# A change to a kernel

A Trainium2 kernel in raw Bass. Each change is traced through the code before it is run; then its result is given, and at the end why.

## The kernel

This version passes the check below. Parts that the changes do not touch are left out, as marked.

~~~python
def build_program(nc, A, out):
    import concourse.bass as bass
    from concourse import mybir
    from concourse.alu_op_type import AluOpType as ALU
    from contextlib import ExitStack
    import numpy as np
    F32, F32R, BF16 = mybir.dt.float32, mybir.dt.float32r, mybir.dt.bfloat16
    I32, U32 = mybir.dt.int32, mybir.dt.uint32
    ACT = mybir.ActivationFunctionType
    AX = mybir.AxisListType
    P = 128
    T, B, D = A["x"].shape
    ROWS = T * B
    NT = ROWS // P
    NJ = B // P
    MC = D // P
    HS = A["L0_attn_q_weight"].shape[1]
    HD = D // HS
    CB, CK, _ = A["ctx_1024"].shape
    HX = 16
    DK = A["L0_xattn_Wq"].shape[1] // HX
    HK = HX * CK
    NC = HX * DK // P
    E = A["L0_ffn_Ws"].shape[1]
    CAP = ROWS // E
    F = A["L0_ffn_W1"].shape[2]
    FC = F // P
    NH = CAP // P
# ... lines 29 to 34 stand in the diff
    out_rows = out.rearrange("t (j p) d -> p (t j) d", p=P)
    out_flat = out.rearrange("t b d -> (t b) d")
    xn3_dram = nc.dram_tensor("xn3_rows", (ROWS, D), F32, kind="Internal").ap()
    xn3_tiles = xn3_dram.rearrange("(i p) d -> p i d", p=P)
    ctx_rows = A["ctx_1024"].rearrange("b k d -> (b k) d").rearrange("(a p) d -> p a d", p=P)
    chunked = lambda w: w.rearrange("(c p) n -> p c n", p=P)
    wq_s = chunked(A["L0_attn_q_weight"].rearrange("m h d -> m (h d)"))
    wv_s = chunked(A["L0_attn_v_weight"].rearrange("m h d -> m (h d)"))
    ow_s = chunked(A["L0_attn_out_w"])
    class At:
# ... lines 45 to 49 left out
        def within(self, count):
            return not isinstance(self.n, int) or 0 <= self.n < count
# ... lines 52 to 60 left out
    def wait(eng, sem, value):
        if isinstance(value, int) and value <= 0:
            return
        eng.wait_ge(sem, value)
    class Order:
        def __init__(self, eng, sem):
            self.eng, self.sem, self.base, self.k = eng, sem, 0, 0
        def __call__(self, ins):
            self.k += 1
            ins.then_inc(self.sem, 1)
            self.eng.wait_ge(self.sem, self.base + self.k)
        def enter(self, i, links):
            self.before, self.links = self.base + self.k, links
            self.base, self.k = self.before + i * links, 0
        def leave(self, rounds):
            assert self.k == self.links, f"{self.k} links in the loop's body"
            self.base, self.k = self.before + rounds * self.links, 0
    ctx = ExitStack()
    with ctx:
        sem = lambda name: ctx.enter_context(nc.semaphore(name))
        def region(tensors, stack=None):
            got = [(stack or ctx).enter_context(nc.sbuf_tensor(n, s, d)) for n, s, d in tensors]
            return got if len(got) > 1 else got[0]
# ... lines 84 to 93 left out
        ident, mask16 = region([("ident", [P, P], F32), ("mask16", [P, P], F32)])
        blk_ones, blk_tri = region([("blk_ones", [P, P], BF16), ("blk_tri", [P, P], BF16)])
        ones_row = region([("ones_row", [33, P], F32R)])
        neg_half = region([("neg_half", [P, NT], F32)])
        eps_col = region([("eps_col", [P, 1], F32)])
        bias_cols, b1_cols = region([("bias_cols", [P, 3 * NC], F32), ("b1_cols", [P, E * FC], F32)])
        bo_bc, ws_sb, bs_bc = region([("bo_bc", [P, D], F32), ("ws_sb", [P, MC, E], F32), ("bs_bc", [P, E], F32)])
        stats, mv, rstd = region([("stats", [P, NT, 6], F32), ("mv", [P, NT, 2], F32), ("rstd", [P, NT], F32)])
        nmean = region([("nmean", [P, NT], F32)])
# ... lines 103 to 109 stand in the diff
        (X,), (onehot, iota_rep, xg) = overlay(
            [("X", [P, NT, D], F32)],
            [("onehot", [P, 2, P, NT], BF16), ("iota_rep", [P, P, NT], BF16), ("xg", [P, 2, NH, D], F32)])
        (bias_row,), (h_hi, h_lo) = overlay(
            [("bias_row", [33, CB, HK], F32R)],
            [("h_hi", [P, FC, CAP], F32R), ("h_lo", [P, FC, CAP], F32R)])
        (G_hi, G_lo), (W1s, W2s) = overlay(
            [("G_hi", [P, CB, MC, HK], F32R), ("G_lo", [P, CB, MC, HK], F32R)],
            [("W1s", [P, 4, MC, F], F32), ("W2s", [P, 4, FC, D], F32)])
        (H_hi, H_lo), attn, (W1_hi, W1_lo, W2_hi, W2_lo) = overlay(
# ... lines 120 to 129 left out
            [("W1_hi", [P, 2, MC, F], F32R), ("W1_lo", [P, 2, MC, F], F32R),
             ("W2_hi", [P, 2, FC, D], F32R), ("W2_lo", [P, 2, FC, D], F32R)])
        (xn1, xnT, q, dif0, sq, acc, wqa, wva, owa, owT, Nw, MTs, dist, ex, den, rden, Wk, ctx_sb,
         bias_raw, b1_raw, ones_raw, bq_wide, outb_bc, Wq) = attn
        dif = [dif0[:], Wq[:].rearrange("p a n -> p (a n)")[:, 0:NP * D].rearrange("p (a n) -> p a n", a=NP)]
        (WqT, mixT, gap, ctxT, Wv, Wo), late, ffn = overlay(
            [("WqT", [P, NC, D], F32), ("mixT", [P, MC, T, P], F32), ("gap", [P, 2 * D], F32),
             ("ctxT", [P, MC, CB * CK], F32), ("Wv", [P, MC, HK], F32),
             ("Wo", [P, NC, D], F32)],
            [("prob", [P, 2, HX, CK], F32), ("xn2", [P, 2, D], F32), ("xT_hi", [P, 2, MC, P], F32R),
# ... lines 140 to 153 stand in the diff
        ld = {n: sem(f"ld_{n}") for n in ("cols", "ctx", "wqa", "attw", "outb", "small", "wq", "wk", "wv")}
        xn3_stored = sem("xn3_stored")
        x2_stored = sem("x2_stored")
        ident_ready, consts_ready, ones_ready = sem("ident_ready"), sem("consts_ready"), sem("ones_ready")
        pool_order, dve_order, act_order = sem("pool_order"), sem("dve_order"), sem("act_order")
        full = [sem(f"full{b}") for b in range(8)]
        cols_ready, ctxT_ready, owT_ready, MT_ready, Nw_ready = (
            sem(n) for n in ("cols_ready", "ctxT_ready", "owT_ready", "MT_ready", "Nw_ready"))
        WqT_ready, bq_wide_ready, kv_zero, kv_ready = (
            sem(n) for n in ("WqT_ready", "bq_wide_ready", "kv_zero", "kv_ready"))
        G_hi_ready, G_ready, brow_hi_ready, brow_ready = (
            sem(n) for n in ("G_hi_ready", "G_ready", "brow_hi_ready", "brow_ready"))
        H_hi_ready, H_ready = sem("H_hi_ready"), sem("H_ready")
        var1_ready, rstd1_ready, xn1_ready, xnT_ready, q_ready = (
            sem(n) for n in ("var1_ready", "rstd1_ready", "xn1_ready", "xnT_ready", "q_ready"))
        dif_ready, sq_ready, dist_ready, ex_ready, weighted, summed, scaled, mixed, mixT_ready = (
            sem(n) for n in ("dif_ready", "sq_ready", "dist_ready", "ex_ready", "weighted", "summed", "scaled",
                             "mixed", "mixT_ready"))
        xb_ready, x1_ready, var2_ready, rstd2_ready = (
            sem(n) for n in ("xb_ready", "x1_ready", "var2_ready", "rstd2_ready"))
# ... lines 174 to 206 left out
        def bank_free(what):
# ... lines 208 to 210 left out
            return banks[b]
        def bank_full(eng, what):
            b, n, _ = where[what]
            eng.wait_ge(full[b], n + 1)
            return banks[b]
# ... lines 216 to 219 left out
        raw = lambda ap: ap.bitcast(F32)
        def bias_load(eng, k, name):
            eng.dma_start(bias_raw[k * NC:(k + 1) * NC, :], A[name].rearrange("(c p) -> c p", p=P)).then_inc(ld["cols"], 16)
        def row_broadcast(ap, n):
            return ap.rearrange("(a n) -> a n", a=1).to_broadcast([P, n])
        def sp_part1(sp):
            def load_x(j):
                sp.dma_start(X[:, j::NJ, :], x_rows[:, j::NJ, :]).then_inc(ld_x[j], 16)
            load_x(0)
            sp.dma_start(wqa[:], wq_s).then_inc(ld["wqa"], 16)
            load_x(1)
            sp.dma_start(ctx_sb[:], ctx_rows).then_inc(ld["ctx"], 16)
            sp.dma_start(owa[:], ow_s).then_inc(ld["attw"], 16)
            sp.dma_start(wva[:], wv_s).then_inc(ld["attw"], 16)
            sp.dma_start(Wq[:], chunked(A["L0_xattn_Wq"])).then_inc(ld["wq"], 16)
            sp.dma_start(Wk[:], chunked(A["L0_xattn_Wk"])).then_inc(ld["wk"], 16)
            load_x(2)
            load_x(3)
            sp.dma_start(Wv[:], chunked(A["L0_xattn_Wv"])).then_inc(ld["wv"], 16)
            sp.dma_start(Wo[:], chunked(A["L0_xattn_Wo"])).then_inc(xn3_stored, 16)
        def pool_constants(pool, order):
# ... lines 241 to 244 left out
            g.affine_select(out=ident[:], in_=ident[:], compare_op=ALU.not_equal, fill=1.0, base=0,
                            pattern=[[-1, P]], channel_multiplier=1).then_inc(ident_ready, 1)
        def pool_tables(pool, order):
# ... lines 248 to 250 left out
            order(g.affine_select(out=m16, in_=m16, compare_op=ALU.is_ge, fill=0.0, base=0,
                                  pattern=[[-HD, P // HD], [0, HD]], channel_multiplier=1))
            order(g.affine_select(out=m16, in_=m16, compare_op=ALU.is_ge, fill=0.0, base=HD - 1,
                                  pattern=[[HD, P // HD], [0, HD]], channel_multiplier=-1))
            order(g.memset(blk_ones[:], 1.0))
            b16 = blk_ones[:].rearrange("p (a n) -> p a n", n=NT)
            order(g.affine_select(out=b16, in_=b16, compare_op=ALU.is_ge, fill=0.0, base=0,
                                  pattern=[[-NT, E], [0, NT]], channel_multiplier=1))
            order(g.affine_select(out=b16, in_=b16, compare_op=ALU.is_ge, fill=0.0, base=NT - 1,
                                  pattern=[[NT, E], [0, NT]], channel_multiplier=-1))
            order(g.affine_select(out=blk_tri[:], in_=blk_ones[:], compare_op=ALU.is_gt, fill=0.0, base=0,
                                  pattern=[[1, P]], channel_multiplier=-1))
# ... lines 263 to 270 stand in the diff
            def inverse_std(tiles, var_ready, n, done):
                pool.wait_ge(var_ready, n)
                order(g.tensor_scalar(rstd[:, tiles], mv[:, tiles, 1], EPS, None, ALU.add))
                k = len(range(*tiles.indices(NT)))
                order(g.tensor_tensor(rstd[:, tiles], rstd[:, tiles], neg_half[:, 0:k], ALU.pow))
                order(g.tensor_tensor(nmean[:, tiles], mv[:, tiles, 0], rstd[:, tiles], ALU.mult))
                g.tensor_scalar(nmean[:, tiles], nmean[:, tiles], -1.0, None, ALU.mult).then_inc(done, 1)
# ... lines 278 to 281 left out
            for s in range(NJ):
                if s >= 1:
                    pool.wait_ge(scaled, s)
                    g.tensor_tensor(acc[:], acc[:], q[:, (s - 1) % 2], ALU.add).then_inc(mixed, 1)
# ... lines 286 to 288 left out
                g.tensor_tensor(X[:, s::NJ, :], X[:, s::NJ, :],
                                outb_bc[:].unsqueeze(1).to_broadcast([P, T, D]), ALU.add).then_inc(xb_ready, 1)
# ... lines 291 to 296 left out
        def pair_sums(eng, w, order):
            order(eng.tensor_tensor(acc[:, 0:2, :], w[:, 0:2, :], w[:, 3:5, :], ALU.add))
            order(eng.tensor_tensor(acc[:, 2:4, :], w[:, 1:3, :], w[:, 3:5, :], ALU.add))
            order(eng.tensor_tensor(acc[:, 1:3, :], acc[:, 1:3, :], w[:, 0:3:2, :], ALU.subtract))
            return eng.tensor_tensor(acc[:, 0:4:3, :], acc[:, 0:4:3, :], w[:, 5:6, :].to_broadcast([P, 2, D]), ALU.add)
        def act_part1(act, order):
# ... lines 303 to 311 left out
            def xnT_evac(j):
                for m in range(MC):
                    ps = bank_full(act, f"T{j}{m}")
                    a.activation(xnT[:, m], v3(ps[:], T), ACT.Copy).then_inc(xnT_ready, 1)
            def q_evac(j, *halves):
                if j >= 2:
                    act.wait_ge(mixed, j - 1)
                for m in halves or range(2):
                    ps = bank_full(act, f"q{j}{m}")
                    a.activation(q[:, j % 2, 2 * m:2 * m + 2], v3(ps[:], 2), ACT.Copy).then_inc(q_ready, 1)
            def WqT_evac(k):
                ps = bank_full(act, f"WqT{k}")
                a.activation(WqT[:, 2 * k:2 * k + 2], v3(ps[:], 2), ACT.Copy).then_inc(WqT_ready, 1)
# ... lines 325 to 334 left out
            def G_evac(c):
                for m in range(MC):
                    ps = bank_full(act, f"G{c}{m}")
                    a.activation(G_hi[:, :, m, c * P:(c + 1) * P], v3(ps[:], CB), ACT.Copy,
                                 scale=DK ** -0.5).then_inc(G_hi_ready, 1)
                ps = bank_full(act, f"brow{c}")
                a.activation(bias_row[:, :, c * P:(c + 1) * P], v3(ps[0:33, :], CB), ACT.Copy,
# ... lines 342 to 345 left out
            act.dma_start(b1_raw[:], A["L0_ffn_b1"].rearrange("e (c p) -> (e c) p", p=P)).then_inc(ld["cols"], 16)
            act.dma_start(outb_bc[:], row_broadcast(A["L0_attn_out_b"], D)).then_inc(ld["outb"], 16)
            act.dma_start(bo_bc[:], row_broadcast(A["L0_xattn_bo"], D)).then_inc(ld["small"], 16)
            act.dma_start(bs_bc[:], row_broadcast(A["L0_ffn_bs"], E)).then_inc(ld["small"], 16)
            act.dma_start(ws_sb[:], chunked(A["L0_ffn_Ws"])).then_inc(ld["small"], 16)
# ... lines 351 to 353 left out
            a.activation(ctxT[:], v3(ps[:], MC), ACT.Copy).then_inc(ctxT_ready, 1)
# ... lines 355 to 357 left out
            a.activation(owT[:], v3(ps[:], MC), ACT.Copy).then_inc(owT_ready, 1)
            ps = bank_full(act, "cols")
            a.activation(bias_cols[:], ps[:, 0:3 * NC], ACT.Copy).then_inc(cols_ready, 1)
            a.activation(b1_cols[:], ps[:, 32:32 + E * FC], ACT.Copy).then_inc(cols_ready, 1)
            WqT_evac(0)
            ps = bank_full(act, "N")
            a.activation(Nw[:], v3(ps[:], MC), ACT.Copy).then_inc(Nw_ready, 1)
            for k in range(1, NC // 2):
                WqT_evac(k)
            for s in range(NJ + 1):
# ... lines 368 to 387 left out
                if s >= 1:
                    for m in range(MC):
                        ps = bank_full(act, f"M{s - 1}{m}")
                        a.activation(mixT[:, m], v3(ps[:], T), ACT.Copy).then_inc(mixT_ready, 1)
# ... lines 392 to 395 left out
        def dve_part1(dve, order):
            v = nc.vector
            def statistics(j, var_ready):
                for t in range(T):
                    ins = v.bn_stats(stats[:, t * NJ + j, :], X[:, t * NJ + j, :])
                order(ins)
                for t in range(T):
                    ins = v.bn_aggr(mv[:, t * NJ + j, :], stats[:, t * NJ + j, :])
                ins.then_inc(var_ready, 1)
            def low_parts(c):
                for m in range(MC):
# ... lines 407 to 409 left out
                    v.scalar_tensor_tensor(out=G_lo[:, :, m, s], in0=v3(ps[:], CB), scalar=DK ** -0.5,
                                           in1=raw(G_hi[:, :, m, s]), op0=ALU.mult, op1=ALU.subtract).then_inc(G_ready, 1)
# ... lines 412 to 414 left out
                v.scalar_tensor_tensor(out=row, in0=v3(ps[32:33, :], CB), scalar=DK ** -0.5,
                                       in1=raw(row), op0=ALU.mult, op1=ALU.subtract).then_inc(brow_ready, 1)
            def add_residual(j):
                dve.wait_ge(xb_ready, j + 1)
                for m in range(2):
                    ps = bank_full(dve, f"y{j}{m}")
                    rows = X[:, 2 * m * NJ + j:(2 * m + 1) * NJ + j + 1:NJ, :]
                    v.tensor_tensor(rows, v3(ps[:], 2), rows, ALU.add).then_inc(x1_ready, 1)
                dve.wait_ge(x1_ready, 2 * (j + 1))
                statistics(j, var2_ready)
            def scale(j):
                dve.wait_ge(summed, j + 1)
                v.tensor_tensor(by_head(acc[:]), by_head(acc[:]),
                                rden[:].rearrange("p a h -> p (a h)").unsqueeze(2).to_broadcast([P, T * HS, HD]),
                                ALU.mult).then_inc(scaled, 1)
            by_head = lambda ap: ap.rearrange("p a (h d) -> p (a h) d", d=HD)
            for j in range(2):
                dve.wait_ge(ld_x[j], 16)
# ... lines 433 to 439 stand in the diff
            dve.wait_ge(cols_ready, 1)
            v.tensor_copy(bq_wide[:], bias_cols[:, 0:NC].unsqueeze(2).to_broadcast([P, NC, 33])).then_inc(bq_wide_ready, 1)
            for s in range(NJ + 1):
                if s < NJ:
                    Q, w = q[:, s % 2], dif[s % 2]
                    dve.wait_ge(q_ready, 2 * (s + 1))
                    if s == 1:
                        dve.wait_ge(WqT_ready, NC // 2)
                    v.tensor_tensor(w[:, 0:3], Q[:, 1:4], Q[:, 0:3], ALU.subtract)
                    v.tensor_tensor(w[:, 3:5], Q[:, 2:4], Q[:, 0:2], ALU.subtract)
                    v.tensor_tensor(w[:, 5:6], Q[:, 3:4], Q[:, 0:1], ALU.subtract).then_inc(dif_ready, 1)
# ... lines 451 to 455 left out
                if s == NJ:
                    dve.wait_ge(scaled, NJ)
                    v.tensor_tensor(acc[:], acc[:], q[:, (NJ - 1) % 2], ALU.add).then_inc(mixed, 1)
                if s < NJ:
# ... lines 460 to 462 left out
                    v.tensor_reduce(dist[:].rearrange("p a h -> p (a h)"),
                                    sq[:].rearrange("p a (h d) -> p (a h) d", d=HD), AX.X, ALU.add).then_inc(dist_ready, 1)
# ... lines 465 to 468 left out
                    v.tensor_tensor(den[:, 0:2], ex[:, 0:2], ex[:, 3:5], ALU.add)
                    order(v.tensor_tensor(den[:, 2:4], ex[:, 1:3], ex[:, 3:5], ALU.add))
                    order(v.tensor_tensor(den[:, 1:3], den[:, 1:3], ex[:, 0:3:2], ALU.add))
                    order(v.tensor_tensor(den[:, 0:4:3], den[:, 0:4:3], ex[:, 5:6].to_broadcast([P, 2, HS]), ALU.add))
                    order(v.tensor_scalar(den[:], den[:], 1.0, None, ALU.add))
                    order(v.reciprocal(rden[:], den[:]))
                    order(v.tensor_scalar(rden[:, 2:4], rden[:, 2:4], -1.0, None, ALU.mult))
                    v.tensor_tensor(by_head(w), by_head(w),
                                    ex[:].rearrange("p a h -> p (a h)").unsqueeze(2).to_broadcast([P, NP * HS, HD]),
                                    ALU.mult).then_inc(weighted, 1)
# ... lines 479 to 594 left out
        LEAD_T, LEAD, LAG = 3, 2, 1
# ... lines 596 to 598 left out
        def run_steps(eng, step, order=None, links=0, before_0=None):
# ... lines 600 to 614 left out
        def pe_H(pe):
            t = nc.tensor
            pe.wait_ge(ld["wv"], 16)
            pe.wait_ge(xn3_stored, 16)
# ... lines 619 to 630 left out
        def act_H(act):
            a = nc.scalar
            for c in range(NC):
# ... lines 634 to 640 left out
                for m in range(2):
                    ps = bank_full(act, f"H{c}{m}")
                    a.activation(H_hi[:, 2 * m:2 * m + 2, c], v3(ps[:], 2), ACT.Copy).then_inc(H_hi_ready, 1)
        def dve_H(dve):
            for c in range(NC):
                for m in range(2):
                    ps = bank_full(dve, f"H{c}{m}")
                    dve.wait_ge(H_hi_ready, 2 * c + m + 1)
                    nc.vector.tensor_tensor(H_lo[:, 2 * m:2 * m + 2, c], v3(ps[:], 2), raw(H_hi[:, 2 * m:2 * m + 2, c]),
                                            ALU.subtract).then_inc(H_ready, 1)
        xn2_ready, xT_full, xT_hi_ready, xT_ready = (sem(n) for n in ("xn2_ready", "xT_full", "xT_hi_ready", "xT_ready"))
        scores_full, max_ready, shifted, exp_ready, rsum_ready, prob_ready = (
            sem(n) for n in ("scores_full", "max_ready", "shifted", "exp_ready", "rsum_ready", "prob_ready"))
        PT_full, PT_hi_ready, PT_ready = sem("PT_full"), sem("PT_hi_ready"), sem("PT_ready")
        x1b_ready, out_full, x2_ready, var3_ready, rstd3_ready, xn3_ready = (
            sem(n) for n in ("x1b_ready", "out_full", "x2_ready", "var3_ready", "rstd3_ready", "xn3_ready"))
        xn3T_full, xn3T_ready, logits_full = sem("xn3T_full"), sem("xn3T_ready"), sem("logits_full")
# ... lines 658 to 662 left out
        def pe_step(pe, k):
            t = nc.tensor
            nxt, new, cur, old = k + LEAD_T, k + LEAD, k, k + (-LAG)
# ... lines 666 to 696 left out
            if old.within(NT):
                s, n = old.slot, old.n
                pe.wait_ge(xn3_ready, n + 1)
                if nxt.within(NT):
                    pe.wait_ge(xT_ready, nxt.n + 1)
# ... lines 702 to 704 left out
            if cur.within(NT):
# ... lines 706 to 712 left out
                mm.then_inc(out_full, 1)
            if old.within(NT):
# ... lines 715 to 719 left out
                mm.then_inc(logits_full, 1)
        def act_step(act, k):
            a = nc.scalar
            nxt, new, cur, old = k + LEAD_T, k + LEAD, k, k + (-LAG)
            if nxt.within(NT):
                s, n = nxt.slot, nxt.n
                wait(act, xT_full, n - 1)
                a.activation(xn2[:, s], X[:, n, :], ACT.Identity, bias=nmean[:, bass.ds(n, 1)],
                             scale=rstd[:, bass.ds(n, 1)]).then_inc(xn2_ready, 1)
            if cur.within(NT):
                s, n = cur.slot, cur.n
                for g in range(2):
                    act.wait_ge(PT_full, 2 * n + g + 1)
                    a.activation(PT_hi[:, s, 4 * g:4 * g + 4], v3(banks[4 + g][:], 4), ACT.Copy).then_inc(PT_hi_ready, 1)
            if nxt.within(NT):
# ... lines 735 to 737 left out
                a.activation(xT_hi[:, s], v3(banks[6][:, 0:D], MC), ACT.Copy).then_inc(xT_hi_ready, 1)
            if old.within(NT):
                s, n = old.slot, old.n
                act.wait_ge(xn3T_full, n + 1)
                a.activation(xn3T[:, s], v3(banks[6][:, 0:D], MC), ACT.Copy).then_inc(xn3T_ready, 1)
# ... lines 743 to 746 left out
        def pool_step(pool, k, order):
            g = nc.gpsimd
            nxt, old, normed = k + LEAD_T, k + (-LAG), k + 1
# ... lines 750 to 754 left out
            if normed.within(NT):
                s, n = normed.slot, normed.n
                pool.wait_ge(rsum_ready, n + 1)
                g.tensor_tensor(prob[:, s], prob[:, s], rsum[:, s].unsqueeze(2).to_broadcast([P, HX, CK]),
                                ALU.mult).then_inc(prob_ready, 1)
            if nxt.within(NT):
                n = nxt.n
                pool.wait_ge(xn2_ready, n + 1)
                g.tensor_tensor(X[:, n, :], X[:, n, :], bo_bc[:], ALU.add).then_inc(x1b_ready, 1)
        def dve_step(dve, k, order):
            v = nc.vector
            nxt, new, cur, old, normed = k + LEAD_T, k + LEAD, k, k + (-LAG), k + 1
            if old.within(NT):
                s, n = old.slot, old.n
                dve.wait_ge(out_full, n + 1)
                dve.wait_ge(x1b_ready, n + 1)
                v.tensor_tensor(X[:, n, :], banks[7][:, 0:D], X[:, n, :], ALU.add).then_inc(x2_ready, 1)
# ... lines 772 to 775 left out
            if old.within(NT):
                last = v.bn_stats(stats3[:, s], X[:, n, :])
            if old.within(NT) or normed.within(NT):
                order(last)
            if normed.within(NT):
                v.reciprocal(rsum[:, normed.slot], sums[:, normed.slot]).then_inc(rsum_ready, 1)
            if old.within(NT):
                v.bn_aggr(mv3[:, s], stats3[:, s]).then_inc(var3_ready, 1)
            if cur.within(NT):
                s, n = cur.slot, cur.n
                for g in range(2):
                    dve.wait_ge(PT_hi_ready, 2 * n + g + 1)
                    c = slice(4 * g, 4 * g + 4)
                    v.tensor_tensor(PT_lo[:, s, c], v3(banks[4 + g][:], 4), raw(PT_hi[:, s, c]),
                                    ALU.subtract).then_inc(PT_ready, 1)
            if old.within(NT):
                s, n = old.slot, old.n
                dve.wait_ge(rstd3_ready, n + 1)
                dve.wait_ge(xn3_stored, 16 * n + 16)
                v.tensor_scalar(xn3[:, s], X[:, n, :], mv3[:, s, 0:1], rstd3[:, s:s + 1],
                                ALU.subtract, ALU.mult).then_inc(xn3_ready, 1)
            if nxt.within(NT):
                s, n = nxt.slot, nxt.n
                dve.wait_ge(xT_hi_ready, n + 1)
                v.tensor_tensor(xT_lo[:, s], v3(banks[6][:, 0:D], MC), raw(xT_hi[:, s]), ALU.subtract).then_inc(xT_ready, 1)
            if new.within(NT):
# ... lines 802 to 808 left out
                for g in range(2):
# ... lines 810 to 812 left out
                    ins = v.tensor_tensor(prob[:, s, hs], ps, mx[:, s, hs].unsqueeze(2).to_broadcast([P, 8, CK]),
                                          ALU.subtract)
                ins.then_inc(shifted, 1)
        def sp_part2(sp):
            for n in range(NT):
                sp.wait_ge(xn3_ready, n + 1)
                sp.wait_ge(xn3_stored, 16 * n + 16)
                sp.dma_start(xn3_tiles[:, n, :], xn3[:, n % 2]).then_inc(xn3_stored, 16)
                if n % NJ == NJ - 1:
                    sp.wait_ge(x2_ready, n + 1)
                    sp.dma_start(out_rows[:, n - NJ + 1:n + 1, :], X[:, n - NJ + 1:n + 1, :]).then_inc(x2_stored, 16)
        def pe_part2(pe):
# ... lines 825 to 827 left out
            pe.wait_ge(ones_ready, 1)
# ... lines 829 to 839 left out
        def pool_part2(pool, order):
            pool.wait_ge(ld["small"], 48)
            run_steps(pool, lambda k: pool_step(pool, k, order), order, NJ)
        logits_ready, shifted3, exp3_ready, probs_ready, keysT_full, count_full, count_ready, trial_ready = (
            sem(n) for n in ("logits_ready", "shifted3", "exp3_ready", "probs_ready", "keysT_full", "count_full",
                             "count_ready", "trial_ready"))
# ... lines 846 to 852 stand in the diff
            order(v.tensor_tensor(logits[:], v3(banks[6][:, D:D + NT * E], NT),
                                  bs_bc[:].unsqueeze(1).to_broadcast([P, NT, E]), ALU.add))
            order(v.tensor_reduce(rowmax[:], logits[:], AX.X, ALU.max))
            v.tensor_tensor(logits[:], logits[:], rowmax[:].unsqueeze(2).to_broadcast([P, NT, E]),
                            ALU.subtract).then_inc(shifted3, 1)
            dve.wait_ge(exp3_ready, 1)
            order(v.tensor_reduce(rowmax[:], logits[:], AX.X, ALU.add))
# ... lines 860 to 879 stand in the diff
            order(v.tensor_scalar(eq[:], keys[:], t_f, None, ALU.is_equal))
            v.tensor_tensor_scan(rank_gt[:], ones_f[:], gt[:], 0.0, ALU.mult, ALU.add)
            order(v.tensor_tensor_scan(rank_eq[:], ones_f[:], eq[:], 0.0, ALU.mult, ALU.add))
            v.tensor_copy(cnt[:, 0:1], rank_gt[:, P - 1:P])
            v.tensor_copy(cnt[:, 1:2], rank_eq[:, P - 1:P]).then_inc(ranks_ready, 1)
            dve.wait_ge(offsets_full, 1)
            order(v.tensor_copy(offs[:, 0:3], banks[1][:, 8:11]))
            order(v.tensor_tensor(offs[:, 1:2], offs[:, 1:2], offs[:, 2:3], ALU.add))
            v.scalar_tensor_tensor(out=rank_gt[:], in0=rank_gt[:], scalar=offs[:, 0:1], in1=gt[:], op0=ALU.add, op1=ALU.mult)
            order(v.scalar_tensor_tensor(out=rank_eq[:], in0=rank_eq[:], scalar=offs[:, 1:2], in1=eq[:],
                                         op0=ALU.add, op1=ALU.mult))
            v.tensor_tensor(keys[:], rank_gt[:], rank_eq[:], ALU.add).then_inc(pos_ready, 1)
            dve.wait_ge(posT_full, 1)
            posT = v3(banks[0][:, 0:P], E)
            order(v.tensor_scalar(second[:], posT, P + 0.5, None, ALU.is_ge))
            order(v.scalar_tensor_tensor(out=posm[:], in0=second[:], scalar=-float(P), in1=posT, op0=ALU.mult, op1=ALU.add))
            dve.wait_ge(vals_split, 1)
            both = second[:].unsqueeze(3).to_broadcast([P, E, NT, NV])
            order(v.tensor_tensor(vals_h[:, :, :, 1], vals[:], both, ALU.mult))
            v.tensor_tensor(vals_h[:, :, :, 0], vals[:], vals_h[:, :, :, 1], ALU.subtract).then_inc(vals_ready, 1)
# ... lines 900 to 905 stand in the diff
            pool.wait_ge(out_full, NT)
            g.iota(iota_rep[:], pattern=[[1, P], [0, NT]], base=1, channel_multiplier=0,
                   allow_small_or_imprecise_dtypes=True).then_inc(iota_ready, 1)
            g.iota(vals[:, :, :, 0], pattern=[[0, E], [1, NT]], base=0, channel_multiplier=0,
                   allow_small_or_imprecise_dtypes=True)
            order(g.iota(vals[:, :, :, 1], pattern=[[0, E], [0, NT]], base=0, channel_multiplier=1,
                         allow_small_or_imprecise_dtypes=True))
            pool.wait_ge(probs_ready, 1)
            order(g.tensor_copy(vals[:, :, :, 2], probs[:]))
            order(g.tensor_tensor(rest[:], probs[:], vals[:, :, :, 2], ALU.subtract))
# ... lines 916 to 928 stand in the diff
            pe.wait_ge(pos_ready, 1)
            t.transpose(banks[0][:, 0:P], keys[:], ident[:]).then_inc(posT_full, 1)
        onehot_ready, list_full, idx_ready, gates_ready = (
# ... lines 932 to 940 stand in the diff
        added = sem("added")
# ... lines 942 to 957 stand in the diff
            for k in EXPERTS:
                nxt2, nxt, cur = k + 2, k + 1, k
# ... lines 960 to 966 stand in the diff
                            wait(pe, h_ready, (FC // 2) * (e - 1) + f // 2 + 1)
                        o = bank[:, (f % 2) * CAP:(f % 2 + 1) * CAP]
                        fs = slice(f * P, (f + 1) * P)
                        for m in range(MC):
                            mm = product3(o, W1_hi[:, s, m, fs], W1_lo[:, s, m, fs], xgT_hi[:, s, m], xgT_lo[:, s, m],
                                          m == 0, m == MC - 1)
                        if f % 2:
                            mm.then_inc(up_full, 1)
                if nxt.within(E):
                    e, s = nxt.n, nxt.slot
                    pe.wait_ge(gathered[s], 32 * (e // 2 + 1))
                    wait(pe, xgT_ready, e)
                    for m in range(MC):
                        for h in range(NH):
                            mm = t.transpose(banks[4][:, m * CAP + h * P:m * CAP + (h + 1) * P],
                                             xg[:, s, h, m * P:(m + 1) * P], ident[:])
                    mm.then_inc(xgT_full, 1)
                if nxt2.within(E):
                    e, s = nxt2.n, nxt2.slot
                    pe.wait_ge(onehot_ready, e + 1)
                    wait(pe, gates_ready, e)
                    for i in range(NT):
                        mm = t.matmul(banks[5][:, 0:NH * NV], onehot[:, s, :, i], vals_h[:, e, i].rearrange("p h v -> p (h v)"),
                                      start=i == 0, stop=i == NT - 1)
# ... lines 991 to 997 stand in the diff
                            if h == 0 and f % 2 == 0:
                                pe.wait_ge(h_ready, (FC // 2) * e + f // 2 + 1)
                            hs = slice(h * P, (h + 1) * P)
                            mm = product3(banks[6 + h][:, 0:D], h_hi[:, f, hs], h_lo[:, f, hs], W2_hi[:, s, f], W2_lo[:, s, f],
                                          f == 0, f == FC - 1)
                        mm.then_inc(down_full, 1)
        def act_part4(act):
            a = nc.scalar
            for k in EXPERTS:
                nxt, cur = k + 1, k
                if cur.within(E):
                    e = cur.n
                    for g in range(FC // 2):
# ... lines 1011 to 1013 left out
                        for f in (2 * g, 2 * g + 1):
                            ins = a.activation(hbuf[:, g % 2, f % 2], banks[g][:, (f % 2) * CAP:(f % 2 + 1) * CAP],
                                               ACT.Gelu_apprx_tanh, bias=b1_cols[:, e * FC + f:e * FC + f + 1])
                        ins.then_inc(gelu_ready, 1)
                if nxt.within(E):
                    e, s = nxt.n, nxt.slot
# ... lines 1020 to 1025 stand in the diff
                    a.activation(W2_hi[:, s], W2s[:, e % 4], ACT.Copy).then_inc(W2_hi_ready, 1)
        def pool_part4(pool, order):
            g = nc.gpsimd
            for k in EXPERTS:
                nxt2, nxt, cur = k + 2, k + 1, k
                if nxt2.within(E):
                    e, s = nxt2.n, nxt2.slot
                    pool.wait_ge(idx_ready, e + 1)
                    if e == 0:
                        pool.wait_ge(xn3_stored, 16 * NT + 16)
                    wait(pool, xgT_full, e - 1)
                    for h in range(NH):
                        g.indirect_dma_start(xg[:, s, h], None, xn3_dram,
                                             bass.IndirectOffsetOnAxis(ap=idx[:, e, h:h + 1], axis=0),
                                             bounds_check=ROWS - 1, oob_is_err=False).then_inc(gathered[s], 16)
                if cur.within(E):
# ... lines 1042 to 1044 left out
                    for h in range(NH):
# ... lines 1046 to 1048 left out
                        g.indirect_dma_start(out_flat, bass.IndirectOffsetOnAxis(ap=idx[:, e, h:h + 1], axis=0),
                                             ybuf[:, h], None, bounds_check=ROWS - 1, oob_is_err=True,
                                             compute_op=ALU.add).then_inc(added, 16)
            pool.wait_ge(added, 16 * NH * E)
        def dve_part4(dve, order):
            v = nc.vector
            dve.wait_ge(iota_ready, 1)
            def outputs(e):
                for h in range(NH):
                    dve.wait_ge(down_full, NH * e + h + 1)
                    dve.wait_ge(b2_loaded, 16 * (e + 1))
                    wait(dve, added, 16 * NH * e)
                    v.tensor_tensor(ybuf[:, h], banks[6 + h][:, 0:D], b2_bc[:, e % 2], ALU.add).then_inc(y_ready, 1)
                    dve.wait_ge(y_ready, NH * e + h + 1)
                    v.tensor_scalar(ybuf[:, h], ybuf[:, h], gates[:, e, h:h + 1], None, ALU.mult).then_inc(yg_ready, 1)
            for k in EXPERTS:
                nxt2, nxt, cur = k + 2, k + 1, k
                if nxt2.within(E):
                    e, s = nxt2.n, nxt2.slot
                    wait(dve, list_full, e - 1)
                    v.tensor_tensor(onehot[:, s], posm[:, e].unsqueeze(1).to_broadcast([P, P, NT]), iota_rep[:],
                                    ALU.is_equal).then_inc(onehot_ready, 1)
                if cur.within(E):
                    e = cur.n
                    for g_ in range(FC // 2):
# ... lines 1074 to 1076 left out
                            wait(dve, down_full, NH * e)
                        fs = slice(2 * g_, 2 * g_ + 2)
                        v.tensor_copy(h_hi[:, fs], hbuf[:, g_ % 2]).then_inc(h_hi_ready, 1)
                        dve.wait_ge(h_hi_ready, n + 1)
                        v.tensor_tensor(h_lo[:, fs], hbuf[:, g_ % 2], raw(h_hi[:, fs]), ALU.subtract).then_inc(h_ready, 1)
                if nxt.within(E):
# ... lines 1083 to 1090 stand in the diff
                    order(v.tensor_copy(list_sb[:, s], v3(banks[5][:, 0:NH * NV], NH)))
# ... lines 1092 to 1098 stand in the diff
                if cur.within(E):
                    outputs(cur.n)
        @block.sync
        def _(sp):
            sp_part1(sp)
            sp_part2(sp)
            sp_part4(sp)
# ... lines 1106 to 1132 left out
def kernel(**inputs):
# ... lines 1134 to 1138 left out
    arrays, A = {}, {}
    for name, a in inputs.items():
        a = np.ascontiguousarray(a)
        arrays[f"in_{name}"] = a
        A[name] = nc.dram_tensor(f"in_{name}", a.shape, mybir.dt.from_np(a.dtype), kind="ExternalInput").ap()
    out = nc.dram_tensor("out_x", inputs["x"].shape, mybir.dt.float32, kind="ExternalOutput").ap()
    build_program(nc, A, out)
    return run_bass_kernel_spmd(nc, [arrays], core_ids=[0]).results[0]["out_x"]
~~~

## The check

Each version is built for the chip and then run in the instruction-level simulator with its race detector on. The run must end, and the outputs must be finite and agree with the reference within bounds. A version can fail by a data race, a semaphore race, a deadlock, NaN or inf, wrong values, a read of memory that it has not written, or a refusal by the build. The simulator fills memory that was never written with NaN and refuses most reads of bytes that still belong to an earlier tile. The race detector takes semaphore waits and drains, with what follows from them, as order. Queue order serves between TensorE's matmuls and transposes, except in the row-tile case below; on another engine it does not order a compute instruction's write after an earlier compute instruction's read, whatever the distance. It also counts as data races, when nothing orders them, two engines on one PSUM bank and 32-partition quadrant, reads included; two matmuls from different row tiles of one tiling mode into one bank and quadrant; and two Pool instructions in which different Q7 cores both read or both write the same 16 partitions, the cores being counted from each operand's start partition. A wait on an engine's compute instruction covers its earlier compute instructions. Most reads of SBUF or PSUM bytes last written under another tensor's name are refused, padding included.

## Change 1, to the kernel above

~~~diff
--- before.py
+++ after.py
@@ -29,6 +29,8 @@
     PAIRS = [(0, 1), (1, 2), (2, 3), (0, 2), (1, 3), (0, 3)]
     NP = len(PAIRS)
     NBITS = 30
+    SEARCHES = NBITS // 2
+    SEARCH_ROUNDS = 3
     EPS = 1e-5
     NV = 5
     x_rows = A["x"].rearrange("t (j p) d -> p (t j) d", p=P)
@@ -103,7 +105,7 @@
         stats3, mv3, rstd3 = region([("stats3", [P, 2, 6], F32), ("mv3", [P, 2, 2], F32), ("rstd3", [P, 2], F32)])
         mx, sums, rsum = region([("mx", [P, 2, HX], F32), ("sums", [P, 2, HX], F32), ("rsum", [P, 2, HX], F32)])
         gates, idx = region([("gates", [P, E, NH], F32), ("idx", [P, E, NH], U32)])
-        bits_f, bits_i = region([("bits_f", [P, NBITS], F32), ("bits_i", [P, NBITS], I32)])
+        trials_f, trials_i = region([("trials_f", [P, SEARCHES + 1, 3], F32), ("trials_i", [P, SEARCHES + 1, 3], I32)])
         probs = region([("probs", [P, E, NT], F32)])
         xn3T = region([("xn3T", [P, 2, MC, P], F32)])
         kv_bd = region([("kv_bd", [P, 2, CB, 2, CK], F32)])
@@ -140,14 +142,14 @@
              ("xT_lo", [P, 2, MC, P], F32R), ("xn3", [P, 2, D], F32),
              ("PT_hi", [P, 2, NC, P], F32R), ("PT_lo", [P, 2, NC, P], F32R)],
             [("xgT_hi", [P, 2, MC, CAP], F32R), ("xgT_lo", [P, 2, MC, CAP], F32R), ("hbuf", [P, 2, 2, CAP], F32),
-             ("ybuf", [P, 2, D], F32), ("keys", [P, P], F32), ("thr", [P, 1], I32), ("trial", [P, 1], I32),
-             ("step_i", [P, 1], I32), ("cnt", [P, 2], BF16), ("junk", [P, P], BF16), ("gt", [P, P], F32),
+             ("ybuf", [P, 2, D], F32), ("keys", [P, P], F32), ("thr", [P, 1], I32), ("trial", [P, 3], I32), ("base", [P, 3], I32), ("reached", [P, 1], F32), ("flags", [P, 3], F32),
+             ("step_i", [P, 1], I32), ("cnt", [P, 3], BF16), ("junk", [P, P], BF16), ("gt", [P, P], F32),
              ("eq", [P, P], F32), ("rank_gt", [P, P], F32), ("rank_eq", [P, P], F32), ("ones_f", [P, P], F32),
              ("offs", [P, 4], F32), ("vals", [P, E, NT, NV], BF16), ("vals_h", [P, E, NT, NH, NV], BF16),
              ("posm", [P, E, NT], BF16), ("second", [P, E, NT], F32), ("list_sb", [P, 2, NH, NV], F32),
              ("rest", [P, E, NT], F32), ("b2_bc", [P, 2, D], F32), ("logits", [P, NT, E], F32), ("rowmax", [P, NT], F32)])
         prob, xn2, xT_hi, xT_lo, xn3, PT_hi, PT_lo = late
-        (xgT_hi, xgT_lo, hbuf, ybuf, keys, thr, trial, step_i, cnt, junk, gt, eq, rank_gt, rank_eq, ones_f, offs,
+        (xgT_hi, xgT_lo, hbuf, ybuf, keys, thr, trial, base, reached, flags, step_i, cnt, junk, gt, eq, rank_gt, rank_eq, ones_f, offs,
          vals, vals_h, posm, second, list_sb, rest, b2_bc, logits, rowmax) = ffn
         banks = [ctx.enter_context(nc.psum_tensor(f"bank{i}", [P, 512], F32)) for i in range(8)]
         ld_x = [sem(f"ld_x{j}") for j in range(NJ)]
@@ -263,8 +265,11 @@
             order(g.memset(ones_raw[:], 0.0))
             order(g.memset(ones_raw[0:1, :], 1.0))
             order(g.memset(ones_raw[32:33, :], 1.0))
-            for b in range(NBITS):
-                g.memset(bits_f[:, b:b + 1], float(2 ** (NBITS - 1 - b)))
+            for r in range(SEARCHES):
+                g.memset(trials_f[:, r, 0:1], float(4 ** (SEARCHES - 1 - r)))
+            order(g.memset(trials_f[:, SEARCHES], 0.0))
+            g.tensor_scalar(trials_f[:, 0:SEARCHES, 1], trials_f[:, 0:SEARCHES, 0], 2.0, None, ALU.mult)
+            g.tensor_scalar(trials_f[:, 0:SEARCHES, 2], trials_f[:, 0:SEARCHES, 0], 3.0, None, ALU.mult)
             g.memset(kv_bd[:], 0.0).then_inc(consts_ready, 1)
         def pool_part1(pool, order):
             g = nc.gpsimd
@@ -433,7 +438,7 @@
                 statistics(j, var1_ready)
             dve.wait_ge(consts_ready, 1)
             order(v.tensor_copy(ones_row[:], ones_raw[:]))
-            v.tensor_copy(bits_i[:], bits_f[:]).then_inc(ones_ready, 1)
+            v.tensor_copy(trials_i[:], trials_f[:]).then_inc(ones_ready, 1)
             ps = bank_full(dve, "MT")
             v.tensor_tensor(MTs[:], v3(ps[:, 0:MC * P], MC), mask16[:].unsqueeze(1).to_broadcast([P, MC, P]),
                             ALU.mult).then_inc(MT_ready, 1)
@@ -846,7 +851,17 @@
         ranks_ready, offsets_full, pos_ready, posT_full, vals_split, vals_ready = (
             sem(n) for n in ("ranks_ready", "offsets_full", "pos_ready", "posT_full", "vals_split", "vals_ready"))
         iota_ready, const_vals = sem("iota_ready"), sem("const_vals")
+        PER_ROUND = SEARCHES // SEARCH_ROUNDS
         flat3 = lambda ap: ap.rearrange("p a b -> p (a b)")
+        EARLY = 2
+        W_loaded = [sem(f"W_loaded{k}") for k in range(4)]
+        W1_hi_ready, W2_hi_ready, W1_ready, W2_ready, W_early = (
+            sem(n) for n in ("W1_hi_ready", "W2_hi_ready", "W1_ready", "W2_ready", "W_early"))
+        def wait_weights(eng, which, e):
+            if e < EARLY:
+                eng.wait_ge(W_early, 2 * e + which + 1)
+            else:
+                eng.wait_ge((W1_ready, W2_ready)[which], e - EARLY + 1)
         def dve_part3(dve, order):
             v = nc.vector
             dve.wait_ge(logits_full, NT)
@@ -860,20 +875,29 @@
             order(v.reciprocal(rowmax[:], rowmax[:]))
             v.tensor_tensor(probs[:].rearrange("p e i -> p i e"), logits[:],
                             rowmax[:].unsqueeze(2).to_broadcast([P, NT, E]), ALU.mult).then_inc(probs_ready, 1)
-            order(v.memset(thr[:], 0))
+            v.memset(thr[:], 0)
             v.memset(ones_f[:], 1.0)
+            order(v.tensor_copy(trial[:], trials_i[:, 0]))
             dve.wait_ge(keysT_full, 1)
             order(v.tensor_copy(keys[:], banks[0][:, 0:P]))
-            with dve.Fori(0, NBITS) as i:
-                order.enter(i, 3)
-                order(v.tensor_tensor(trial[:], thr[:], bits_i[:, bass.ds(i, 1)], ALU.bitwise_or))
-                v.tensor_scalar(junk[:], keys[:], trial[:].bitcast(F32), None, ALU.is_ge, ALU.add,
-                                accum_out=cnt[:, 0:1]).then_inc(count_ready, 1)
-                dve.wait_ge(count_full, i + 1)
-                order(v.tensor_scalar(step_i[:], banks[1][:, 0:1], CAP - 0.5, bits_f[:, bass.ds(i, 1)],
-                                      ALU.is_ge, ALU.mult))
-                order(v.tensor_tensor(thr[:], thr[:], step_i[:], ALU.bitwise_or))
-            order.leave(NBITS)
+            with dve.Fori(0, SEARCH_ROUNDS) as i:
+                order.enter(i, 3 * PER_ROUND)
+                for r in range(PER_ROUND):
+                    search = i * PER_ROUND + r
+                    low = lambda k, n=3: trials_f[:].rearrange("p a b -> p (a b)")[:, bass.ds(3 * k, n)]
+                    for b in range(3):
+                        ins = v.tensor_scalar(junk[:], keys[:], trial[:, b:b + 1].bitcast(F32), None,
+                                              ALU.is_ge, ALU.add, accum_out=cnt[:, b:b + 1])
+                    ins.then_inc(count_ready, 1)
+                    v.tensor_tensor(base[:], thr[:].to_broadcast([P, 3]),
+                                    trials_i[:].rearrange("p a b -> p (a b)")[:, bass.ds(3 * (search + 1), 3)], ALU.bitwise_or)
+                    dve.wait_ge(count_full, search + 1)
+                    order(v.tensor_scalar(flags[:], banks[1][:, 0:3], CAP - 0.5, None, ALU.is_ge, ALU.add,
+                                          accum_out=reached[:]))
+                    order(v.tensor_tensor(step_i[:], reached[:], low(search, 1), ALU.mult))
+                    v.tensor_tensor(trial[:], base[:], step_i[:].to_broadcast([P, 3]), ALU.bitwise_or)
+                    order(v.tensor_tensor(thr[:], thr[:], step_i[:], ALU.bitwise_or))
+            order.leave(SEARCH_ROUNDS)
             t_f = thr[:].bitcast(F32)
             dve.wait_ge(xn3_stored, 16 * NT + 16)
             v.tensor_scalar(gt[:], keys[:], t_f, None, ALU.is_gt)
@@ -900,6 +924,11 @@
         def act_part3(act):
             act.wait_ge(shifted3, 1)
             nc.scalar.activation(logits[:], logits[:], ACT.Exp).then_inc(exp3_ready, 1)
+            act.wait_ge(out_full, NT)
+            for e in range(EARLY):
+                act.wait_ge(W_loaded[e], 32)
+                nc.scalar.activation(W1_hi[:, e], W1s[:, e], ACT.Copy).then_inc(W1_hi_ready, 1)
+                nc.scalar.activation(W2_hi[:, e], W2s[:, e], ACT.Copy).then_inc(W2_hi_ready, 1)
         def pool_part3(pool, order):
             g = nc.gpsimd
             pool.wait_ge(x2_stored, 16 * NT // NJ)
@@ -916,13 +945,19 @@
             order(g.tensor_copy(vals[:, :, :, 3], rest[:]))
             order(g.tensor_tensor(rest[:], rest[:], vals[:, :, :, 3], ALU.subtract))
             g.tensor_copy(vals[:, :, :, 4], rest[:]).then_inc(vals_split, 1)
+            for e in range(EARLY):
+                pool.wait_ge(W1_hi_ready, e + 1)
+                g.tensor_tensor(W1_lo[:, e], W1s[:, e], raw(W1_hi[:, e]), ALU.subtract).then_inc(W_early, 1)
+                pool.wait_ge(W2_hi_ready, e + 1)
+                g.tensor_tensor(W2_lo[:, e], W2s[:, e], raw(W2_hi[:, e]), ALU.subtract).then_inc(W_early, 1)
         def pe_part3(pe):
             t = nc.tensor
             pe.wait_ge(probs_ready, 1)
             t.transpose(banks[0][:, 0:P], flat3(probs[:]), ident[:]).then_inc(keysT_full, 1)
-            with pe.Fori(0, NBITS) as i:
-                pe.wait_ge(count_ready, i + 1)
-                t.matmul(banks[1][:, 0:1], blk_ones[:], cnt[:, 0:1], start=True, stop=True).then_inc(count_full, 1)
+            with pe.Fori(0, SEARCH_ROUNDS) as i:
+                for r in range(PER_ROUND):
+                    pe.wait_ge(count_ready, i * PER_ROUND + r + 1)
+                    t.matmul(banks[1][:, 0:3], blk_ones[:], cnt[:], start=True, stop=True).then_inc(count_full, 1)
             pe.wait_ge(ranks_ready, 1)
             t.matmul(banks[1][:, 8:10], blk_tri[:], cnt[:, 0:2], start=True, stop=True)
             t.matmul(banks[1][:, 10:11], blk_ones[:], cnt[:, 0:1], start=True, stop=True).then_inc(offsets_full, 1)
@@ -932,9 +967,6 @@
             sem(n) for n in ("onehot_ready", "list_full", "idx_ready", "gates_ready"))
         gathered = [sem("gathered0"), sem("gathered1")]
         xgT_full, xgT_hi_ready, xgT_ready = sem("xgT_full"), sem("xgT_hi_ready"), sem("xgT_ready")
-        W_loaded = [sem(f"W_loaded{k}") for k in range(4)]
-        W1_hi_ready, W2_hi_ready, W1_ready, W2_ready = (
-            sem(n) for n in ("W1_hi_ready", "W2_hi_ready", "W1_ready", "W2_ready"))
         up_full, gelu_ready, h_hi_ready, h_ready, down_full, y_ready, yg_ready, b2_loaded = (
             sem(n) for n in ("up_full", "gelu_ready", "h_hi_ready", "h_ready", "down_full", "y_ready", "yg_ready",
                              "b2_loaded"))
@@ -942,16 +974,22 @@
         EXPERTS = [At(0, e, 2) for e in range(-2, E)]
         def sp_part4(sp):
             sp.wait_ge(scores_full, NT)
-            sp.wait_ge(offsets_full, 1)
             for e in range(E):
                 if e >= 4:
-                    sp.wait_ge(W1_ready, e - 3)
-                    sp.wait_ge(W2_ready, e - 3)
+                    wait_weights(sp, 0, e - 4)
+                    wait_weights(sp, 1, e - 4)
+                    sp.wait_ge(gathered[(e - 3) % 2], 32 * ((e - 3) // 2 + 1))
                 sp.dma_start(W1s[:, e % 4], A["L0_ffn_W1"][e].rearrange("(c p) f -> p c f", p=P)).then_inc(W_loaded[e % 4], 16)
                 sp.dma_start(W2s[:, e % 4], A["L0_ffn_W2"][e].rearrange("(c p) d -> p c d", p=P)).then_inc(W_loaded[e % 4], 16)
+                if e == 0:
+                    sp.wait_ge(logits_full, NT)
+                    sp.wait_ge(xn3_stored, 16 * NT + 16)
                 if e >= 2:
-                    sp.wait_ge(y_ready, 2 * (e - 1))
-                    sp.wait_ge(b2_loaded, 16 * e)
+                    continue
+                sp.dma_start(b2_bc[:, e % 2], row_broadcast(A["L0_ffn_b2"][e], D)).then_inc(b2_loaded, 16)
+            for e in range(2, E):
+                sp.wait_ge(y_ready, 2 * (e - 1))
+                sp.wait_ge(b2_loaded, 16 * e)
                 sp.dma_start(b2_bc[:, e % 2], row_broadcast(A["L0_ffn_b2"][e], D)).then_inc(b2_loaded, 16)
         def pe_part4(pe):
             t = nc.tensor
@@ -960,7 +998,7 @@
                 if cur.within(E):
                     e, s = cur.n, cur.slot
                     pe.wait_ge(xgT_ready, e + 1)
-                    pe.wait_ge(W1_ready, e + 1)
+                    wait_weights(pe, 0, e)
                     for f in range(FC):
                         bank = banks[f // 2]
                         if f % 2 == 0:
@@ -991,7 +1029,7 @@
                     mm.then_inc(list_full, 1)
                 if cur.within(E):
                     e, s = cur.n, cur.slot
-                    pe.wait_ge(W2_ready, e + 1)
+                    wait_weights(pe, 1, e)
                     for h in range(NH):
                         wait(pe, y_ready, NH * (e - 1) + h + 1)
                         for f in range(FC):
@@ -1020,6 +1058,8 @@
                     act.wait_ge(xgT_full, e + 1)
                     wait(act, up_full, (FC // 2) * (e - 1))
                     a.activation(xgT_hi[:, s], v3(banks[4][:], MC), ACT.Copy).then_inc(xgT_hi_ready, 1)
+                    if e < EARLY:
+                        continue
                     act.wait_ge(W_loaded[e % 4], 32 * (e // 4 + 1))
                     a.activation(W1_hi[:, s], W1s[:, e % 4], ACT.Copy).then_inc(W1_hi_ready, 1)
                     wait(act, down_full, NH * (e - 1))
@@ -1083,8 +1123,9 @@
                     e, s = nxt.n, nxt.slot
                     dve.wait_ge(xgT_hi_ready, e + 1)
                     v.tensor_tensor(xgT_lo[:, s], v3(banks[4][:], MC), raw(xgT_hi[:, s]), ALU.subtract).then_inc(xgT_ready, 1)
-                    dve.wait_ge(W1_hi_ready, e + 1)
-                    v.tensor_tensor(W1_lo[:, s], W1s[:, e % 4], raw(W1_hi[:, s]), ALU.subtract).then_inc(W1_ready, 1)
+                    if e >= EARLY:
+                        dve.wait_ge(W1_hi_ready, e + 1)
+                        v.tensor_tensor(W1_lo[:, s], W1s[:, e % 4], raw(W1_hi[:, s]), ALU.subtract).then_inc(W1_ready, 1)
                 if nxt2.within(E):
                     e, s = nxt2.n, nxt2.slot
                     dve.wait_ge(list_full, e + 1)
@@ -1092,7 +1133,7 @@
                     v.scalar_tensor_tensor(out=idx[:, e], in0=list_sb[:, s, :, 0], scalar=float(P), in1=list_sb[:, s, :, 1],
                                            op0=ALU.mult, op1=ALU.add).then_inc(idx_ready, 1)
                     v.tensor_reduce(gates[:, e], list_sb[:, s, :, 2:NV], AX.X, ALU.add).then_inc(gates_ready, 1)
-                if nxt.within(E):
+                if nxt.within(E) and nxt.n >= EARLY:
                     e, s = nxt.n, nxt.slot
                     dve.wait_ge(W2_hi_ready, e + 1)
                     v.tensor_tensor(W2_lo[:, s], W2s[:, e % 4], raw(W2_hi[:, s]), ALU.subtract).then_inc(W2_ready, 1)
~~~

### Trace

1. Hunks in order.
- Constants: `SEARCHES` = 15, `SEARCH_ROUNDS` = 3.
- `bits_f/bits_i` become `trials_f/trials_i` [P,16,3].
- ffn overlay: `trial` [P,3], new `base`, `reached`, `flags`, `cnt` [P,3] BF16.
- pool_tables: memsets of `trials_f` columns and two Pool `tensor_scalar`.
- dve_part1: copy `trials_f` to `trials_i`.
- `PER_ROUND` = 5, `EARLY` = 2, the W semaphores moved up, new `W_early`, `wait_weights`.
- dve_part3: two bits per search; `junk`, `cnt`, `base`, `flags`, `reached`, `step_i`, `trial`, `thr`, bank 1 columns 0:3.
- act_part3: early `W1_hi/W2_hi` copies, slots 0 and 1.
- pool_part3: early `W1_lo/W2_lo`, `W_early`.
- pe_part3: 3x5 matmuls into `banks[1][:, 0:3]`.
- sp_part4: `offsets_full` wait removed, new waits at e == 0, b2 loads for e >= 2 in a second loop, `gathered` wait.
- pe/act/dve part 4: `wait_weights`, early experts skipped.

2. Pool tables. The 15 memsets write `trials_f[:, r, 0:1]`; `order(g.memset(trials_f[:, SEARCHES], 0.0))` waits on a later Pool instruction, which covers them before the two `tensor_scalar` read column 0. Those two both read column 0 with no wait between them, but both start at partition 0, so the same Q7 core reads the same 16 partitions. They write columns 1 and 2, disjoint bytes. `consts_ready` on the `kv_bd` memset covers both. Largest value 3·4^14 = 805306368 is exact in fp32 and fits int32. All 48 columns are written before the DVE copy.

3. Before the loop. `v.memset(thr[:], 0)` is now unwaited, but `order(v.tensor_copy(trial[:], trials_i[:, 0]))` follows and covers it. `trials_i` was written on DVE and is covered by the many DVE orders since.

4. Order count: three `order` calls per search, 15 per round, equal to `links` = 3·5. `count_ready` gets one increment per search; PE waits `i*5+r+1`, 1 to 15; DVE waits `count_full` at `search + 1`. Last index: search 14 reads `bass.ds(45, 3)` of 48 columns, the zero row, and `low(14, 1)` reads column 42. In bounds.

5. Hazards inside one search.
- `trial` and `base`: `v.tensor_tensor(trial[:], base[:], step_i...)` is unwaited, but the following `order` on `thr` covers it before the next search reads `trial` and rewrites `base`.
- `base` is written without a wait; `order(flags...)` comes later on DVE and covers it before `trial` reads it.
- `thr` is read by the `base` instruction and rewritten after two orders.
- `trial` is rewritten after the counts read it: `count_full` follows from `count_ready` on the third count, which covers the first two.
- `cnt` rewrite against PE's read, and bank 1 rewrite against DVE's read: `count_full` orders the first, `order(flags)` then `count_ready` the second.

6. The three counts: `for b in range(3): ins = v.tensor_scalar(junk[:], keys[:], trial[:, b:b + 1]..., accum_out=cnt[:, b:b + 1])`, with only `ins.then_inc(count_ready, 1)` on the last. All three write the whole of `junk[:]`, [P,128] BF16, with no semaphore wait or drain between them. Does anything order write b=1 after write b=0? The check takes waits and drains as order, and queue order serves between TensorE instructions; for other engines it names write-after-read as unordered. The Trainium skill, "VectorE: DVE Perf Modes", states that an instruction that is not held starts before earlier ones finish, and that the per-op DRAIN is not a visibility fence. These three have the same start quadrants and pointer scalar at quadrant 0, so none is held. In the old loop each `junk` write was separated from the next by `count_full` and orders. Here two same-engine writes to the same bytes stand unordered at search 0. The check's text does not name same-engine write-after-write explicitly, so this is a likely race, not a certain one. The values of `junk` are never read.

7. Search values. Trials are thr|4^k, thr|2·4^k, thr|3·4^k, increasing, so counts are non-increasing and `reached` in 0..3 is the two-bit digit. `step_i` = reached·4^k, converted to I32. Next `trial` = thr | next trials | step, correct. Each `cnt` is at most 128, exact in BF16. After search 14 the zero row gives `trial` = thr, unused. Arithmetic agrees with the old search.

8. Removed `sp.wait_ge(offsets_full, 1)`. `W1s/W2s` overlay `G_hi/G_lo`; `scores_full` at NT remains and covers PE's reads of G (the score matmuls are left out). `b2_bc` lies in the ffn overlay over `late` tensors. By bytes: xgT_hi and xgT_lo 4096 each, hbuf 4096, ybuf 2048 when D = CAP = 256, so `b2_bc` can land over `xn3` or `PT_*`. The e == 0 waits come before the first b2 load: `logits_full` at NT follows the last `out_full` matmul and `xn3T`, hence `xn3_ready`; `xn3_stored` at 16·NT+16 covers the last `xn3` store. `PT_lo` writes precede the out matmul. These close the overlay.

9. b2 loads for e = 0 and 1 share `b2_loaded` with no wait between them; DVE waits 16 at e = 0. The old code also issued e = 0 and 1 without `b2_loaded` wait (that wait was only for e >= 2), so two in-flight DMAs feed a wait for 16 both before and after. The old version had the W loads of e = 1 between them as now; the structure is unchanged, and the increments and waits are the same numbers. A residual semaphore-race risk remains but is not new.

10. Early weights. `W1_hi..W2_lo` overlay `H_hi/H_lo`; `act.wait_ge(out_full, NT)` covers PE's last H reads. ACT waits `W_loaded[e]` 32. Pool waits `W1_hi_ready` e+1, which carries both facts. `W_early` counts: W1 e0 = 1, W2 e0 = 2, W1 e1 = 3, W2 e1 = 4, matching `2*e + which + 1`. For e = 2, ACT's part-4 increment makes `W1_hi_ready` 3, DVE waits 3, then `W1_ready` = 1 = e−2+1. ACT's `W1_hi[:, 0]` rewrite for e = 2 follows `xgT_full` 3; PE issues those transposes after the up matmuls of expert 1 and 0, so it is covered, and those waited on `W_early`. `W2_hi` slot 0 follows `down_full` NH·1, expert 0's down, which waited `W_early` 2.

11. Deadlock? SP's first loop at e = 7 needs weights of expert 3 and `gathered[0]` 96 (expert 4) before any b2 load for e >= 2. Expert 4's gather is at Pool k = 2, needing `idx_ready` 5 (DVE k = 2, before `outputs(2)`) and `xgT_full` 3; Pool's earlier scatters need outputs 0 and 1, whose b2 is loaded. `W2_ready` for expert 3 comes at DVE k = 2, also before `outputs(2)`, needing `down_full` NH·2 on ACT. With E = 8 (E·NT = P, NT = 16) the loop ends, b2 for e = 2 waits `y_ready` 2 and loads. `outputs(2)` then proceeds. No cycle. SP's e = 1 weights wait on `logits_full`, reached in part 2; ACT's wait on them precedes only part 4.

12. Weighing. Counts, bounds, values, overlays and the SP reordering all close. The one open place is step 6: three back-to-back DVE writes of `junk[:]` with no wait, met on every schedule in the first search. Accumulator ops split into two instructions do not add a semaphore wait. If the detector accepts same-engine write-after-write in queue order, the version passes; the check's wording singles out write-after-read, which leaves real room for that. With order defined by waits and drains, the forecast leans to a pass only if that allowance holds; the wording that queue order fails for "a write after an earlier read" suggests writes after writes are accepted, and then the riskiest access is the early b2 load, closed by the e == 0 waits. The forecast is a pass, with the `junk` race the main risk.

Verdict before the run: it passes the check (chance of passing: 55 in 100).

### Result

The version failed with a data race.

~~~text
RaceCondition: Single-core race (core 0)
WRITE(junk) without proper synchronization with prior op WRITE(junk) which is DVE instruction #392, but this WRITE is only synchronized with DVE instructions through #391.
Prior Instruction I-1916 : DVE TensorScalarPtr out=[dt.bfloat16@junk_set:[[128, 128], [1, 128]], dt.bfloat16@cnt_set:[[3, 128], [1, 1]]] in=[dt.float32@keys_set:[[128, 128], [1, 128]], dt.float32@trial_set:[[3, 128], [1, 1]]] op0=AluOpType.is_ge reverse0=False op1=AluOpType.add reverse1=False apply_transpose=False is_tensor_scalar_addr=False is_scalar_tensor_tensor=False is_tensor_tensor_scan=False negate_second_output=False 
Current Instruction I-1917 : DVE TensorScalarPtr out=[dt.bfloat16@junk_set:[[128, 128], [1, 128]], dt.bfloat16@cnt_set+1:[[3, 128], [1, 1]]] in=[dt.float32@keys_set:[[128, 128], [1, 128]], dt.float32@trial_set+1:[[3, 128], [1, 1]]] op0=AluOpType.is_ge reverse0=False op1=AluOpType.add reverse1=False apply_transpose=False is_tensor_scalar_addr=False is_scalar_tensor_tensor=False is_tensor_tensor_scan=False negate_second_output=False 
~~~

## Trying a fix

Step 6 found it: I-1916 is the `b = 0` count and I-1917 the `b = 1` count, their outputs being `cnt_set` and `cnt_set+1`. Both write all of `junk_set`; the second is synchronized only through #391, the first being #392. Each count needs its own discard area, which adds no wait.

~~~diff
--- before.py
+++ after.py
@@ -144,5 +144,5 @@
             [("xgT_hi", [P, 2, MC, CAP], F32R), ("xgT_lo", [P, 2, MC, CAP], F32R), ("hbuf", [P, 2, 2, CAP], F32),
              ("ybuf", [P, 2, D], F32), ("keys", [P, P], F32), ("thr", [P, 1], I32), ("trial", [P, 3], I32), ("base", [P, 3], I32), ("reached", [P, 1], F32), ("flags", [P, 3], F32),
-             ("step_i", [P, 1], I32), ("cnt", [P, 3], BF16), ("junk", [P, P], BF16), ("gt", [P, P], F32),
+             ("step_i", [P, 1], I32), ("cnt", [P, 3], BF16), ("junk", [P, 3, P], BF16), ("gt", [P, P], F32),
              ("eq", [P, P], F32), ("rank_gt", [P, P], F32), ("rank_eq", [P, P], F32), ("ones_f", [P, P], F32),
              ("offs", [P, 4], F32), ("vals", [P, E, NT, NV], BF16), ("vals_h", [P, E, NT, NH, NV], BF16),
@@ -887,5 +887,5 @@
                     low = lambda k, n=3: trials_f[:].rearrange("p a b -> p (a b)")[:, bass.ds(3 * k, n)]
                     for b in range(3):
-                        ins = v.tensor_scalar(junk[:], keys[:], trial[:, b:b + 1].bitcast(F32), None,
+                        ins = v.tensor_scalar(junk[:, b], keys[:], trial[:, b:b + 1].bitcast(F32), None,
                                               ALU.is_ge, ALU.add, accum_out=cnt[:, b:b + 1])
                     ins.then_inc(count_ready, 1)
~~~

The three counts now write disjoint bytes of `junk` and `cnt`, and the `order` calls separate each search from the next. No link or semaphore count changes. `junk` grows by 512 bytes per partition in the ffn overlay, which likely has room beside the earlier sets, and shifts later tensors such as `b2_bc`; its waits cover the old readers. A hidden second fault in the early weights or the shared `b2_loaded` is the main risk. Chance of passing: 70 in 100.

The patched version failed with a data race.

~~~text
RaceCondition: Single-core race (core 0)
WRITE(junk) without proper synchronization with prior op READ(xn3) that updates xn3_stored to 272, but this WRITE only waited on xn3_stored >= 256. The prior op is SDMA packets on HWDGE queue of SP (qSPDynamicHW) engines 0,1,2,3,4,5,6,7,8,9,10,11,12,13,14,15 (#30 on engine 0).
Prior Instruction I-117 :  SP DMACopy wait:S[xn3_stored]>=256 out=[dt.float32@xn3_rows_set+491520:[[256, 128], [1, 256]]] in=[dt.float32@xn3_set+256:[[512, 128], [1, 256]]] queue=qSPDynamicHW mode=Copy oob_is_err=True cce_op=AluOpType.bypass single_packet=False ant_dge_precooked=True  update:S[xn3_stored]+=16
[cut]
~~~

### A second try, on top of the first

The first fault is gone, but the patch brought this one. `xn3` is 2048 bytes per partition; its second slot, `xn3_set+256`, starts 1024 bytes in. The overlaid `keys` takes 512 bytes from likely the same start, and the small tensors likely padded to 32 bytes take 224. `junk` of 256 bytes therefore ended before that slot; at 768 bytes it enters it. I-117 stores slot 1 for the last tile, n = 15, raising `xn3_stored` to 272. DVE had waited only for 16 * 15 + 16 = 256 in `dve_step`; its wait for 272 stands after the search. The rest of the message is cut. `junk` has to lie outside the second slot of `xn3`, unless DVE first waits for that store. Placing it last, after `rowmax`, keeps the search free of a wait on that store.

~~~diff
--- before.py
+++ after.py
@@ -144,12 +144,13 @@
             [("xgT_hi", [P, 2, MC, CAP], F32R), ("xgT_lo", [P, 2, MC, CAP], F32R), ("hbuf", [P, 2, 2, CAP], F32),
              ("ybuf", [P, 2, D], F32), ("keys", [P, P], F32), ("thr", [P, 1], I32), ("trial", [P, 3], I32), ("base", [P, 3], I32), ("reached", [P, 1], F32), ("flags", [P, 3], F32),
-             ("step_i", [P, 1], I32), ("cnt", [P, 3], BF16), ("junk", [P, 3, P], BF16), ("gt", [P, P], F32),
+             ("step_i", [P, 1], I32), ("cnt", [P, 3], BF16), ("gt", [P, P], F32),
              ("eq", [P, P], F32), ("rank_gt", [P, P], F32), ("rank_eq", [P, P], F32), ("ones_f", [P, P], F32),
              ("offs", [P, 4], F32), ("vals", [P, E, NT, NV], BF16), ("vals_h", [P, E, NT, NH, NV], BF16),
              ("posm", [P, E, NT], BF16), ("second", [P, E, NT], F32), ("list_sb", [P, 2, NH, NV], F32),
-             ("rest", [P, E, NT], F32), ("b2_bc", [P, 2, D], F32), ("logits", [P, NT, E], F32), ("rowmax", [P, NT], F32)])
+             ("rest", [P, E, NT], F32), ("b2_bc", [P, 2, D], F32), ("logits", [P, NT, E], F32), ("rowmax", [P, NT], F32),
+             ("junk", [P, 3, P], BF16)])
         prob, xn2, xT_hi, xT_lo, xn3, PT_hi, PT_lo = late
-        (xgT_hi, xgT_lo, hbuf, ybuf, keys, thr, trial, base, reached, flags, step_i, cnt, junk, gt, eq, rank_gt, rank_eq, ones_f, offs,
-         vals, vals_h, posm, second, list_sb, rest, b2_bc, logits, rowmax) = ffn
+        (xgT_hi, xgT_lo, hbuf, ybuf, keys, thr, trial, base, reached, flags, step_i, cnt, gt, eq, rank_gt, rank_eq, ones_f, offs,
+         vals, vals_h, posm, second, list_sb, rest, b2_bc, logits, rowmax, junk) = ffn
         banks = [ctx.enter_context(nc.psum_tensor(f"bank{i}", [P, 512], F32)) for i in range(8)]
         ld_x = [sem(f"ld_x{j}") for j in range(NJ)]
~~~

`junk` now likely lies over `PT_lo`, whose readers finished before `logits_full` reached NT, as for `logits` beside it. `gt` to `rowmax` move down 256 bytes from the layout of change 1. `ones_f`, written before the 272 wait, still starts beyond `xn3`, and `gt` is written after that wait. The three counts stay disjoint. The remaining risk is a later fault, such as the early weights or the `b2_loaded` pair. Chance of passing: 77 in 100.

The patched version passed the check.

The run shows both races gone. The patched version was not run on a chip. The patch cures the fault: three disjoint slices replace one shared area, and no wait is added. It gives up 512 more bytes of scratch in the overlay. The first forecast's "its waits cover the old readers" holds for `b2_bc` but not for the enlarged `junk`: no DVE wait before the search covered the last `xn3` store. The 32-byte padding and the place over `PT_lo` rest on a left-out overlay helper, and the matmuls that read `PT_lo` are left out too.

## Why change 1 failed

The check takes only waits and drains as order here; its queue-order allowance is for TensorE. Before the change, `dve.wait_ge(count_full, i + 1)` and the `order` waits stood between one `junk` write and the next.

The second fault has its own rule: an engine's write over bytes that a DMA issued from SP reads must be ordered after that DMA's full completion, by a wait of its own or through another wait. The DVE wait for `16 * NT + 16` protects `gt`, but stands after the search; `junk` was safe only by its place.

No printed line reads `junk`, so the order of the first pair cannot reach an output on a chip. The second race could: overwriting a row before its store reads it would put wrong data in `xn3_dram`. The Trainium skill, "VectorE: DVE Perf Modes", measures stale same-engine reads after writes; that is not this pair of writes.

The trace in hindsight. Step 6 found the pair, "two same-engine writes to the same bytes stand unordered at search 0", then downgraded it: "a likely race, not a certain one". Step 12 kept it only as "the main risk" and forecast a pass: the wording "suggests writes after writes are accepted". That assumed, without support, that the check's mention of a write after an earlier read lists the only unordered case. The check defines order as waits and drains and grants queue order between TensorE instructions; these are DVE instructions, and the loop over `b` prints no wait. With an unordered overlap on every schedule, the forecast should have been a failure by a data race.

Step 8 weighed the overlay for `b2_bc`. The same weighing was owed to the DVE tensors written during the search, as the first try showed when it enlarged `junk` in place. Step 9 closed on the risk being "not new"; the patched version keeps those two `b2_loaded` loads unchanged, so the check accepts them, which settles nothing about the chip.

To carry over. When a change unrolls an `accum_out` instruction on DVE into several back-to-back copies, check whether they share the discarded main output; two DVE writes of the same bytes with no wait or drain between them are a race for the detector even if nothing reads those bytes. When the cure enlarges a tensor in an overlay, recount which older tensor each byte lies on, and which wait ends that tensor's last use, a DMA's read included.
